# A change to a kernel

A Trainium2 kernel in raw Bass. Each change is traced through the code before it is run; then its result is given, and at the end why.

## The inputs

From the reference program:

~~~python
kernel_name = 'mk_adaln_attn_ffn_d1_seqx_r8_84e520'
~~~

The reference program's inputs, by name, type and shape:

~~~text
x: float32 [32, 32, 512]
itok_B_78_3631: int32 [32]
itok_Bx16_0_63: int32 [32, 16]
itok_B_207_1644: int32 [32]
L0_cond_log_dt: float32 [32]
L0_cond_C: float32 [32, 64, 2]
L0_cond_log_A_real: float32 [32, 64]
L0_cond_A_imag: float32 [32, 64]
L0_cond_D: float32 [32]
L0_attn_w_qkv: float32 [6144, 512]
L0_attn_w_dense: float32 [512, 4096]
L0_cond2_Wq: float32 [4096, 512]
L0_cond2_Wk: float32 [1024, 512]
L0_cond2_Wv: float32 [1024, 512]
L0_cond2_Wo: float32 [512, 4096]
L0_cond2_q_norm_w: float32 [128]
L0_cond2_k_norm_w: float32 [128]
L0_cond2_k_cache: float32 [64, 32, 8, 128]
L0_cond2_v_cache: float32 [64, 32, 8, 128]
L0_ffn_lora_A: float32 [8, 16, 512]
L0_ffn_lora_B: float32 [8, 512, 16]
L0_ffn_W: float32 [512, 512]
L0_ffn_bias: float32 [512]
L0_ffn_lora_weights: float32 [8]
~~~

## The kernel

This version passes the check below. Parts that the changes do not touch are left out, as marked.

~~~python
from contextlib import ExitStack
import numpy as np
import concourse.bass as bass
from concourse import mybir
F32 = mybir.dt.float32
F32R = mybir.dt.float32r
I32 = mybir.dt.int32
ALU = mybir.AluOpType
ACT = mybir.ActivationFunctionType
X = mybir.AxisListType.X
P = 128
B, S, E = 32, 32, 512
TOK = B * S
EC = E // P
TT = TOK // P
HALF = TOK // 2
HQ, HK, D = 32, 8, 128
# ... lines 18 to 43 left out
I_STEPS, J_STEPS = 16, 32
# ... lines 45 to 58 left out
C_COLS = C_RUNPOS + 1
# ... lines 60 to 81 left out
class Chain:
    def __init__(self, eng, sem):
        self.eng, self.sem, self.n = eng, sem, 0
    def __call__(self, instruction):
        self.n += 1
        instruction.then_inc(self.sem, 1)
        self.eng.wait_ge(self.sem, self.n)
# ... lines 89 to 109 left out
class Weights:
    def __init__(self, ctx, nc):
        self.raw = ctx.enter_context(nc.sbuf_tensor("w_raw", [P, 2, EC, 5 * D], F32))
        self.hi = ctx.enter_context(nc.sbuf_tensor("w_hi", [P, 2, EC, 5 * D], F32R))
        self.lo = ctx.enter_context(nc.sbuf_tensor("w_lo", [P, 2, EC, 5 * D], F32R))
HG = 8
GROUPS = S // HG
NA = ANG - 2
TOEP = 7
KERNELS_AFTER = {2: 5, 3: 11}
def ssm_conv(nc, io, cst, x_res, y_hi, y_lo, weights, space):
    with ExitStack() as ctx:
        sb = lambda name, shape, dt=F32: ctx.enter_context(nc.sbuf_tensor(name, shape, dt))
        ps = lambda name, shape: ctx.enter_context(nc.psum_tensor(name, shape, F32))
        sem = lambda name: ctx.enter_context(nc.semaphore(name))
# ... lines 125 to 131 left out
        ang = sb("ang", [P, S, NA])
# ... lines 133 to 189 left out
        def _(sp):
            sp.dma_start(modes[:, :, :].rearrange("p i h -> p (i h)"), io["modes"]).then_inc(modes_in, 16)
            sp.dma_start(cst[:, :], io["cst"]).then_inc(cst_in, 16)
# ... lines 193 to 198 left out
            sp.dma_start(x_res[:, :, :], io["xT"].rearrange("(c p) n -> p c n", p=P)).then_inc(x_in, 16)
# ... lines 200 to 242 left out
        def _(act):
# ... lines 244 to 250 left out
            nc.scalar.activation(step_ang[:, :, :], step_ang[:, :, :], ACT.Sin).then_inc(step_sines_ready, 1)
            def take_kernel(g):
                act.wait_ge(kern_done, g + 1)
                nc.scalar.activation(group(kern, g).rearrange("i h j -> i (h j)"), p_kern[:, g, 0:HG * J_STEPS],
                                     ACT.Copy).then_inc(kern_taken, 1)
            for g in range(GROUPS):
                act.wait_ge(angles_ready, g + 1)
                nc.scalar.activation(group(ang, g), group(ang, g), ACT.Sin).then_inc(sines_ready, 1)
                take_kernel(g)
            act.wait_ge(v_weights_in, 32)
            for q in range(S // 4):
                act.wait_ge(y_ready, q + 1)
                nc.scalar.activation(four_heads(y_hi[:, :, :], q), four_heads(y_flat, q), ACT.Copy).then_inc(hi_ready, 1)
                if q < EC:
                    for n, c in v_pieces(q):
                        nc.scalar.activation(weights.hi[:, n, c, 0:E], weights.raw[:, n, c, 0:E], ACT.Copy).then_inc(v_weights_hi, 1)
# ... lines 267 to 358 left out
        def _(pe):
            def kernels(g):
                pe.wait_ge(coef_ready, g + 1)
                for h in range(HG):
                    last = pe.matmul(p_kern[:, g, h * J_STEPS:(h + 1) * J_STEPS], coef[:, g * HG + h, :],
                                     ang[:, g * HG + h, 2 * I_STEPS:NA], start=True, stop=True)
                last.then_inc(kern_done, 1)
            def convolve(s):
# ... lines 367 to 369 left out
                for d in range(EC):
                    last = pe.matmul(p_conv[:, s // 4 % 2, s % 4, :, :], toep[:, s % TOEP, d * P:(d + 1) * P],
                                     u_rev[:, EC - 1 - d:2 * EC - 1 - d, s, :], start=(d == 0 and s % 4 == 0), stop=(d == EC - 1),
                                     skip_group_check=True)
                last.then_inc(conv_done, 1)
# ... lines 375 to 387 left out
def gqa(nc, io, cst, x_res, y_hi, y_lo, weights, tables):
    with ExitStack() as ctx:
        sb = lambda name, shape, dt=F32: ctx.enter_context(nc.sbuf_tensor(name, shape, dt))
        sem = lambda name: ctx.enter_context(nc.semaphore(name))
        w_raw, w_hi, w_lo = weights.raw[:, 0], weights.hi[:, 0], weights.lo[:, 0]
# ... lines 393 to 398 left out
        v_out = sb("v_out", [P, 2, E])
# ... lines 400 to 407 left out
        w_in = sem("w_in")
# ... lines 409 to 415 left out
        v_stored = [sem(f"v_stored{i}") for i in range(2)]
# ... lines 417 to 442 left out
        v_rows = io["v_attn"].rearrange("(t p) n -> p t n", p=P)
# ... lines 444 to 449 left out
        def _(sp):
            sp.dma_start(w_raw[:, :, 0:E], w_qkv[:, :, 0:E]).then_inc(w_in, 16)
            sp.dma_start(w_raw[:, :, E:5 * D], w_qkv[:, :, HQ * D:HQ * D + D]).then_inc(w_in, 16)
            sp.dma_start(wd_raw[:, :, :], w_dense[:, 0:G, :]).then_inc(wd_in, 16)
            for t in range(VT):
                sp.wait_ge(proj_taken, t + 1)
                sp.dma_start(v_rows[:, t % TT, t // TT * E:(t // TT + 1) * E], v_out[:, t % 2, :]).then_inc(v_stored[t % 2], 16)
            for i in range(2):
                sp.wait_ge(v_stored[i], 16 * VT // 2)
            def body(k, first, last):
                q_col, k_col, v_col = sp.snap(k * (G * D) + G * D), sp.snap(k * D + (HQ + 1) * D), sp.snap(k * D)
                d_row = sp.snap(k * G + G)
                if not first:
                    sp.wait_ge(val_done, 2 * k)
                sp.dma_start(v_nat[:, :, :], v_rows[:, :, bass.ds(v_col, D)]).then_inc(v_in, 16)
                if last:
                    sp.wait_ge(w_lo_ready, EC * HK)
                    sp.dma_start(weights.raw[:, 0, :, 0:E], w_next[:, :, 0:E]).then_inc(w_next_in, 16)
                    sp.wait_ge(wd_lo_ready, G * HK)
                    sp.dma_start(weights.raw[:, 1, :, 0:E], w_next[:, :, E:2 * E]).then_inc(w_next_in, 16)
                else:
                    sp.wait_ge(w_lo_ready, EC * (k + 1))
                    sp.dma_start(w_raw[:, :, 0:E], w_qkv[:, :, bass.ds(q_col, E)]).then_inc(w_in, 16)
                    sp.dma_start(w_raw[:, :, E:5 * D], w_qkv[:, :, bass.ds(k_col, D)]).then_inc(w_in, 16)
                    sp.wait_ge(wd_lo_ready, G * (k + 1))
                    sp.dma_start(wd_raw[:, :, :], w_dense[:, bass.ds(d_row, G), :]).then_inc(wd_in, 16)
# ... lines 476 to 479 left out
        def _(act):
            def split_w(k):
                act.wait_ge(w_in, 32 * k + 32)
                act.wait_ge(proj_done, TT if isinstance(k, int) and k == 0 else k * QT + VT)
                nc.scalar.activation(w_hi[:, :, :], w_raw[:, :, :], ACT.Copy).then_inc(w_hi_ready, 1)
            def split_next():
                act.wait_ge(w_next_in, 16)
                act.wait_ge(proj_done, VT + HK * QT)
                nc.scalar.activation(w_hi[:, :, 0:E], w_raw[:, :, 0:E], ACT.Copy).then_inc(w_hi_ready, 1)
            for t in range(VT):
# ... lines 490 to 492 left out
                if t >= 2:
                    act.wait_ge(v_stored[t % 2], 16 * (t // 2))
                nc.scalar.activation(v_out[:, t % 2, :], p_proj[:, t % 2, :], ACT.Copy).then_inc(proj_taken, 1)
# ... lines 496 to 498 left out
            def split_values(k, hf):
                act.wait_ge(val_done, 2 * k + hf + 1)
                for j in range(4):
                    nc.scalar.activation(pick(o_hi, hf, j), p_val[:, j, :, :].rearrange("p bg (g s) -> p bg g s", s=S),
                                         ACT.Copy).then_inc(o_hi_ready, 1)
            def split_wd(k):
# ... lines 505 to 509 left out
                for c in range(G):
                    nc.scalar.activation(wd_hi[:, c, :], wd_raw[:, c, :], ACT.Copy).then_inc(wd_hi_ready, 1)
            def body(k, first, last):
                for i in range(QT):
                    act.wait_ge(proj_done, k * QT + VT + i + 1)
                    hf, head = i // (G + 1), i % (G + 1)
                    if head < G:
                        to = q_t[:, hf * B // 2:(hf + 1) * B // 2, head, :]
                    else:
                        to = k_t[:, hf * HALF:(hf + 1) * HALF].rearrange("p (b s) -> p b s", s=S)
                    nc.scalar.activation(to, p_proj[:, i % 2, :].rearrange("p (b s) -> p b s", s=S), ACT.Copy).then_inc(proj_taken, 1)
# ... lines 521 to 541 left out
            for i in range(OT):
                act.wait_ge(out_added, (HK - 1) * OT + i + 3)
                at = slice(i // EC * HALF, (i // EC + 1) * HALF)
                nc.scalar.activation(y_hi[:, i % EC, at], x_res[:, i % EC, at], ACT.Copy).then_inc(x_hi_ready, 1)
        @block.vector
        def _(v):
# ... lines 548 to 582 left out
            def split_w(k, c):
# ... lines 584 to 586 left out
                v.tensor_tensor(w_lo[:, c, cols], w_raw[:, c, cols], w_hi[:, c, cols].bitcast(F32), ALU.subtract).then_inc(w_lo_ready, 1)
# ... lines 588 to 628 left out
            def split_x(i):
                v.wait_ge(x_hi_ready, i + 1)
                at = slice(i // EC * HALF, (i // EC + 1) * HALF)
                v.tensor_tensor(y_lo[:, i % EC, at], x_res[:, i % EC, at], y_hi[:, i % EC, at].bitcast(F32), ALU.subtract).then_inc(x_lo_ready, 1)
# ... lines 633 to 638 left out
        def _(pe):
# ... lines 640 to 648 left out
            def product_tile(k, i, between=lambda: None, final=False):
# ... lines 650 to 656 left out
                to = slice(i % EC * P, (i % EC + 1) * P)
# ... lines 658 to 673 left out
            def values(k, hf, first):
                if hf == 0:
                    pe.wait_ge(v_in, 16 * k + 16)
                pe.wait_ge(turned, 2 * k + hf + 1)
                if not (first and hf == 0):
                    pe.wait_ge(o_lo_ready, 8 * k + 4 * hf)
                for n in range(B // 2):
                    bg, j = n // 4, n % 4
                    rows = slice(S * j, S * j + S)
                    mm = pe.matmul(p_val[:, j, bg, :], v_nat[rows, hf * 4 + bg, :], probs_t[rows, hf, bg, :],
                                   start=True, stop=True)
                mm.then_inc(val_done, 1)
# ... lines 686 to 715 left out
def _loop(eng, start, end, body):
    with eng.Fori(start, end) as i:
        body(i)
QKV_CHUNKS = (HQ + 2 * HK) * D // E
LAG = 3
class PageTables:
    def __init__(self, ctx, nc):
        sb = lambda name, shape, dt=F32: ctx.enter_context(nc.sbuf_tensor(name, shape, dt))
# ... lines 724 to 730 left out
        self.keys_0 = sb("keys_0", [P, NPP + 1, HK, S])
        self.own_len = sb("own_len", [P, TT], I32)
        self.norm_w = sb("norm_w", [P, 2, D])
        sem = lambda name: ctx.enter_context(nc.semaphore(name))
        self.table_in = sem("table_in")
# ... lines 736 to 741 stand in the diff
        self.kq_in_0 = sem("kq_in0")
    def page_numbers(self, nc, b):
        return nc.values_load_multi_w_load_instructions(self.pages[0:1, bass.ds(b * NPP, NPP)], engines=(mybir.EngineType.SP,),
                                                        min_val=0, max_val=PAGES - 1,
                                                        skip_runtime_bounds_check_because="make_rows bounds the table on the chip")[1]
    def load_keys(self, sp, numbers, which, keys, done, k_pages):
        for j in which:
            sp.dma_start(keys[:, j, :, :].rearrange("p h s -> p (h s)"),
                         k_pages[bass.ds(numbers[j], 1), :, :].rearrange("o d n -> (o d) n")).then_inc(done, 16)
# ... lines 751 to 762 left out
    def make_rows(self, v, cst):
        v.wait_ge(self.table_in, 32)
        v.tensor_copy(self.len_f[:, :], self.len_i[:, :]).then_inc(self.len_ready, 1)
        v.tensor_scalar(self.pages[:, :], self.pages[:, :], 0, PAGES - 1, ALU.max, ALU.min).then_inc(self.pages_ready, 1)
        v.wait_ge(self.pages_ready, 1)
        v.tensor_copy(self.pages_f[:, :], self.pages[:, :]).then_inc(self.pages_ready, 1)
        v.wait_ge(self.pages_ready, 2)
        pages = self.pages_f[:, :].rearrange("p (b n) -> p b n", b=B)
        v.tensor_tensor(pages, pages, bc(cst[:, C_RUNPAGE:C_RUNPAGE + NPP], 1, [P, B, NPP]), ALU.mult).then_inc(self.pages_ready, 1)
        v.wait_ge(self.pages_ready, 3)
        v.tensor_reduce(self.rows_f[:, :, :], self.pages_f[:, :].rearrange("p (b g n) -> p b g n", b=B, g=GATHERS), X, ALU.add).then_inc(self.pages_ready, 1)
        v.wait_ge(self.pages_ready, 4)
        v.tensor_scalar(self.rows[:, :, :], self.rows_f[:, :, :], float(PSIZE // RUN), cst[:, C_RUNPOS:C_RUNPOS + 1],
                        ALU.mult, ALU.add).then_inc(self.rows_ready, 1)
def cached_qkv(nc, io, cst, x_res, x_hi, x_lo, weights, tables):
    with ExitStack() as ctx:
        sb = lambda name, shape, dt=F32: ctx.enter_context(nc.sbuf_tensor(name, shape, dt))
        sem = lambda name: ctx.enter_context(nc.semaphore(name))
        w_raw, w_hi, w_lo = (a[:, :, :, 0:E] for a in (weights.raw, weights.hi, weights.lo))
        len_i, norm_w = tables.own_len, tables.norm_w
        pos = sb("pos", [P, TT])
        quarter = sb("quarter", [P, 2])
        ang = sb("ang3", [P, 2, TT, D // 2])
        turns = sb("turns3", [P, 2, TT, D // 2])
        rot = sb("rot", [P, 2, 2, TT, D])
        squares = sb("squares", [P, 4, 4])
        rms = sb("rms", [P, 4, 4])
        eps = sb("eps", [P, 1])
        inv_rms = sb("inv_rms", [P, 4, 4])
        squared = sb("squared", [P, 4, D])
        part_a = sb("part_a", [P, 4, 4, D])
        part_b = sb("part_b", [P, 4, 4, D])
        stage = x_res[:, 2:4, :].rearrange("p c (i b h s) -> p (c i) b h s", i=2, b=4, h=4)
        v_out = sb("v3_out", [P, 2, E])
        p_tile = ctx.enter_context(nc.psum_tensor("p_tile", [P, 4, E], F32))
        p_turn = ctx.enter_context(nc.psum_tensor("p_turn", [P, 2, 4, P], F32))
        ident = cst[:, C_ID:C_ID + P]
        len_in = tables.own_in
        x_kept = sem("x_kept")
        w_in = [sem(f"w3_in{i}") for i in range(2)]
        step_s = sem("rot_step")
        angles3 = sem("angles3")
        sines3 = sem("sines3")
        hi_piece = sem("hi_piece")
# ... lines 807 to 813 stand in the diff
        rotated = sem("rotated")
        turned = sem("turned3")
        staged = sem("staged")
        stored = tables.qk_stored
        w_all = io["w_vkq_t"].rearrange("(c p) n -> p c n", p=P)
        v_rows = io["v_new"].rearrange("(t p) n -> p t n", p=P)
# ... lines 820 to 827 stand in the diff
            def load_w(n, slot, col):
# ... lines 829 to 880 stand in the diff
                elif u == 0:
                    act.wait_ge(x_kept, 16 * EC)
                nc.scalar.activation(stage[:, i % 4, :, :, :].rearrange("p b h s -> p h b s"),
# ... lines 884 to 944 stand in the diff
            step(v.memset(eps[:, :], EPS))
            step(v.memset(quarter[:, 0:1], 0.25))
            step(v.memset(quarter[:, 1:2], 0.0))
            for f in range(2):
                step(v.tensor_tensor(ang[:, f, :, :], bc(pos[:, :], 2, [P, TT, D // 2]),
                                     bc(cst[:, C_INVF:C_INVF + D // 2], 1, [P, TT, D // 2]), ALU.mult))
# ... lines 951 to 959 stand in the diff
                        w = bc(norm_w[:, which, at], 1, [P, TT, D // 2])
# ... lines 961 to 967 stand in the diff
                v.wait_ge(inv_ready, u + 1)
                if not (isinstance(u, int) and u < 4):
                    v.wait_ge(turned, u - 3)
                for h in range(4):
                    inv = inv_rms[:, i % 4, h:h + 1]
                    head = p_tile[:, i % 4, h * D:(h + 1) * D]
                    v.scalar_tensor_tensor(out=part_a[:, i % 4, h, :], in0=head, scalar=inv, in1=rot[:, key, 0, i % TT, :],
                                           op0=ALU.mult, op1=ALU.mult)
# ... lines 976 to 988 stand in the diff
                t = m * PAIR + i
                if i % TT == 0 and not (isinstance(t, int) and t == 0):
                    pe.wait_ge(lo_piece, (2 * m + i // TT) * EC)
                if not (isinstance(t, int) and t < 4):
                    pe.wait_ge(tile_taken, t - 3)
                rows = slice(i % TT * P, (i % TT + 1) * P)
                for c in range(EC):
                    mm = three_pass(pe, p_tile[:, i % 4, :], x_hi[:, c, rows], x_lo[:, c, rows],
# ... lines 997 to 1022 stand in the diff
        self.hi = ctx.enter_context(nc.sbuf_tensor("wo_hi", [P, 2, G, E], F32R))
        self.lo = ctx.enter_context(nc.sbuf_tensor("wo_lo", [P, 2, G, E], F32R))
        self.out_stored = [ctx.enter_context(nc.semaphore(f"out_stored{i}")) for i in range(2)]
        self.head_0 = ctx.enter_context(nc.sbuf_tensor("o_head_0", [P, B, G * S], F32))
        self.p_val = ctx.enter_context(nc.psum_tensor("p4_val", [P, 4, E], F32))
# ... lines 1028 to 1039 left out
    def take_values(self, nc, act, outs, slot, after):
        act.wait_ge(self.new_done, after + 1)
        nc.scalar.activation(outs[:, slot, :].rearrange("p (f h n) -> p f h n", f=2, h=4),
                             self.p_val[:, :, 0:2 * P].rearrange("p h (f n) -> p f h n", f=2), ACT.Copy).then_inc(self.out_ready, 1)
# ... lines 1044 to 1046 left out
def cached_attention(nc, io, cst, x_res, wo, tables):
    with ExitStack() as ctx:
        sb = lambda name, shape, dt=F32: ctx.enter_context(nc.sbuf_tensor(name, shape, dt))
        sem = lambda name: ctx.enter_context(nc.semaphore(name))
# ... lines 1051 to 1060 left out
        probs = sb("probs4", [P, 8, KEYS])
# ... lines 1062 to 1073 left out
        kq_in = (tables.kq_in_0, sem("kq_in1"))
# ... lines 1075 to 1119 left out
        def _(sp):
# ... lines 1121 to 1124 left out
            def body(m, first):
                for slot in range(2):
                    b = 2 * m + slot
                    done = kq_in[slot]
                    if first and slot == 1:
                        for i in range(4):
                            sp.wait_ge(tables.qk_stored[i], QK_STORES)
                    if not (first and slot == 0):
                        numbers = tables.page_numbers(nc, b)
                    if not first:
                        sp.wait_ge(k_lo_ready, (b - 1) * SPLITS)
                    if not (first and slot == 0):
                        tables.load_new(sp, b, queries[:, slot, :], keys[slot], done, qk)
                        tables.load_keys(sp, numbers, range(NPP), keys[slot], done, k_pages)
# ... lines 1139 to 1144 stand in the diff
            _loop(sp, 1, B // 2, lambda m: body(m, False))
            sp.dma_start(wo.raw[:, :, :, :], io["w_o_t"][0:2 * G * P, :].rearrange("(s g p) n -> p s g n", s=2, p=P)).then_inc(wo_in, 16)
            store(B // 2 - 1, 0)
        @block.gpsimd
        def _(pool):
            v_flat = v_pages.rearrange("o (t r) n -> (o t) (r n)", r=RUN)
            def gather(to, rows, source, done):
                pool.indirect_dma_start(to, None, source, bass.IndirectOffsetOnAxis(ap=rows, axis=0)).then_inc(done, 16)
# ... lines 1153 to 1156 left out
            def body(m, first):
                for slot in range(2):
                    b = 2 * m + slot
                    if not first:
                        pool.wait_ge(val_done, (b - 1) * HK)
                    if not (first and slot == 0):
                        row = pool.snap(b) if not first else b
                        if not first:
                            hold_wait(0)
                        nc.gpsimd.tensor_copy(rows_now[:, slot, :], rows[:, bass.ds(row, 1), :].rearrange("p o n -> p (o n)")).then_inc(rows_placed, 1)
                        pool.wait_ge(rows_placed, b + 1)
                        hold_wait(1)
                    for n in range(GATHERS):
                        gather(vals[:, slot, n, :], rows_now[:, slot, n:n + 1], v_flat, vals_gathered[slot])
# ... lines 1171 to 1178 left out
        def _(act):
            def split_hi(m, i):
                r = m * RB + i
                slot, k = i // HK, i % HK
                if k == 0:
                    return
                if k == 1:
                    act.wait_ge(kq_in[slot], LOADS * m + LOADS)
                if not (isinstance(r, int) and r < 2):
                    act.wait_ge(scores_done, r - 1)
                if k in QUERY_AT:
                    nc.scalar.activation(q_hi[:, slot, QUERY_AT[k]], queries[:, slot, QUERY_AT[k]], ACT.Copy).then_inc(q_hi_ready, 1)
                nc.scalar.activation(k_hi[:, i % 2, :].rearrange("p (n s) -> p n s", s=S), keys[slot][:, :, k, :], ACT.Copy).then_inc(k_hi_ready, 1)
# ... lines 1192 to 1196 left out
            def take_turned(m, i):
# ... lines 1198 to 1201 left out
                nc.scalar.activation(probs_t[:, i % 2, :, :], p_turn[:, :, :], ACT.Copy).then_inc(turned_taken, 1)
            def gather_new(m, i):
                if i % NEW == NEW - 1:
# ... lines 1205 to 1209 left out
                    nc.scalar.activation(probs_n[:, q % 2, :, :], probs[:, q % 2 * NEW:(q % 2 + 1) * NEW, CACHE:KEYS],
                                         ACT.Copy).then_inc(new_gathered, 1)
            def take_turned_new(m, q):
# ... lines 1213 to 1216 left out
                nc.scalar.activation(probs_nt[:, q % 2, :], p_val[:, 0, (2 + q % 2) * P:(3 + q % 2) * P], ACT.Copy).then_inc(new_taken, 1)
            def take_values(m, slot):
                if not (isinstance(m, int) and m == 0):
                    act.wait_ge(out_stored[slot], 32 * m)
                wo.take_values(nc, act, outs, slot, 2 * m + slot)
            def late(m, i):
# ... lines 1223 to 1228 left out
            def body(m, first):
                for i in range(RB):
                    split_hi(m, i)
                    step_of(m, i - 4, first, gather_new)
                    step_of(m, i - 5, first, late)
                    step_of(m, i - 2, first, exponent)
                    step_of(m, i - 6, first, later)
            body(0, True)
            _loop(act, 1, B // 2, lambda m: body(m, False))
            for i in range(RB, RB + 6):
# ... lines 1239 to 1246 left out
                if RB < i <= RB + G:
                    act.wait_ge(wo_in, 16)
                    nc.scalar.activation(wo.hi[:, 0, i - RB - 1, :], wo.raw[:, 0, i - RB - 1, :], ACT.Copy).then_inc(wo_hi_ready, 1)
        @block.vector
        def _(v):
            v.memset(pool_carrier[:, :], 1.0).then_inc(carrier_ready, 1)
            v.wait_ge(tables.len_ready, 1)
# ... lines 1254 to 1257 left out
            def split_lo(m, i):
                slot, k = i // HK, i % HK
                if k == 0:
                    return
                if k in QUERY_AT:
                    v.wait_ge(q_hi_ready, 4 * m + 2 * slot + (1 if k == 1 else 2))
                    v.tensor_tensor(q_lo[:, slot, QUERY_AT[k]], queries[:, slot, QUERY_AT[k]],
                                    q_hi[:, slot, QUERY_AT[k]].bitcast(F32), ALU.subtract).then_inc(q_lo_ready, 1)
                v.wait_ge(k_hi_ready, splits_to(m, i))
                v.tensor_tensor(k_lo[:, i % 2, :].rearrange("p (n s) -> p n s", s=S), keys[slot][:, :, k, :],
                                k_hi[:, i % 2, :].rearrange("p (n s) -> p n s", s=S).bitcast(F32), ALU.subtract).then_inc(k_lo_ready, 1)
# ... lines 1269 to 1286 left out
            def body(m, first):
                for i in range(RB):
                    step_of(m, i - 2, first, mask_scores)
                    split_lo(m, i)
                    step_of(m, i - 3, first, normalise)
                    if i % HK == 0:
                        make_mask(m, i // HK)
# ... lines 1294 to 1308 left out
        def _(pe):
# ... lines 1310 to 1344 left out
            def values(m, i):
# ... lines 1346 to 1366 left out
            def body(m, first):
                for i in range(RB):
                    scores(m, i)
                    step_of(m, i - 3, first, transposes)
                    step_of(m, i - 4, first, values)
# ... lines 1372 to 1376 left out
def output_ffn(nc, io, x_res, wo):
    with ExitStack() as ctx:
        sb = lambda name, shape, dt=F32: ctx.enter_context(nc.sbuf_tensor(name, shape, dt))
        sem = lambda name: ctx.enter_context(nc.semaphore(name))
# ... lines 1381 to 1384 left out
        w_raw, w_hi, w_lo = wo.raw, wo.hi, wo.lo
# ... lines 1386 to 1394 left out
        w_in = [sem(f"w5_in{i}") for i in range(2)]
# ... lines 1396 to 1414 left out
        PAIRS = HK // 2
# ... lines 1416 to 1424 left out
        def _(sp):
# ... lines 1426 to 1430 left out
            for to, name in ((lora_a[:, :], "lora_a"), (lora_b[:, :], "lora_b_t")):
                sp.dma_start(to, io[name]).then_inc(ffn_in, 16)
# ... lines 1433 to 1436 left out
            def body(m, first, last):
                for slot in range(2):
                    k = 2 * m + slot
                    oc, wr = sp.snap(k * P + 2 * P), sp.snap(k * G + 2 * G)
                    if not (first and slot == 0):
                        sp.wait_ge(w_lo_ready, k)
                    sp.dma_start(w_raw[:, slot, :, :], w_o[:, bass.ds(wr, G), :]).then_inc(w_in[slot], 16)
                    sp.wait_ge(o_lo_ready, 2 * k + 1)
                    sp.dma_start(o_raw[slot][:, :, :], o_all[:, :, bass.ds(oc, P)]).then_inc(o_in[slot], 16)
            body(0, True, False)
            sp.dma_start(x_res[:, :, :], io["x_mid"].rearrange("(c p) n -> p c n", p=P)).then_inc(x_back, 16)
            _loop(sp, 1, PAIRS - 1, lambda m: body(m, False, False))
            rows = io["out_t"].rearrange("(c p) n -> p c n", p=P)
            for i in range(OT):
                sp.wait_ge(final_ready, i + 1)
                sp.dma_start(rows[:, i % EC, tokens[i // EC]], x_res[:, i % EC, tokens[i // EC]]).then_inc(final_out, 16)
            sp.wait_ge(final_out, 16 * OT)
        @block.scalar
        def _(act):
            def body(m, first, last):
                for slot in range(2):
                    k = 2 * m + slot
                    start = first and slot == 0
                    if not first:
                        act.wait_ge(w_in[slot], 16 * m)
# ... lines 1462 to 1464 left out
                    if not start:
                        nc.scalar.activation(w_hi[:, slot, :, :], w_raw[:, slot, :, :], ACT.Copy).then_inc(w_hi_ready, 1)
                        act.wait_ge(o_in[slot], 16 * (m + slot))
                    for hf in range(2):
# ... lines 1469 to 1475 left out
                        nc.scalar.activation(o_hi[:, halves[hf], :], o_raw[slot][:, halves[hf], :], ACT.Copy).then_inc(o_hi_ready, 1)
# ... lines 1477 to 1481 left out
            nc.scalar.activation(w_hi[:, 0, :, :], w_ffn[:, :, :], ACT.Copy).then_inc(ffn_hi_ready, 1)
            for i in range(OT):
# ... lines 1484 to 1486 left out
                nc.scalar.activation(y_part(o_hi, i), y3[:, i % EC, tokens[i // EC]], ACT.Copy).then_inc(y_hi_ready, 1)
        @block.gpsimd
        def _(pool):
            def split_lo(m, slot):
                pool.wait_ge(w_hi_ready, 2 * m + slot)
                nc.gpsimd.tensor_tensor(w_lo[:, slot, :, :], w_raw[:, slot, :, :], w_hi[:, slot, :, :].bitcast(F32),
                                        ALU.subtract).then_inc(w_lo_ready, 1)
            def body(m):
                for slot in range(2):
                    split_lo(m, slot)
# ... lines 1497 to 1499 left out
        def _(v):
# ... lines 1501 to 1513 left out
            def body(m, first, last):
                for slot in range(2):
                    k = 2 * m + slot
                    for i in range(OT):
# ... lines 1518 to 1525 left out
                        if last and slot == 1:
                            if i < EC:
                                v.wait_ge(ffn_hi_ready, 1)
                                v.tensor_tensor(w_lo[:, 0, i, :], w_ffn[:, i, :], w_hi[:, 0, i, :].bitcast(F32), ALU.subtract).then_inc(ffn_lo_ready, 1)
# ... lines 1530 to 1551 left out
        def _(pe):
            def body(m, first, last):
                for slot in range(2):
# ... lines 1555 to 1557 left out
                    for i in range(OT):
# ... lines 1559 to 1562 left out
                        to = slice(i % EC * P, (i % EC + 1) * P)
# ... lines 1564 to 1581 left out
            for i in range(OT):
# ... lines 1583 to 1587 left out
                for c in range(EC):
                    to = slice(i % EC * P, (i % EC + 1) * P)
                    mm = three_pass(pe, p_out[:, i % 4, :], w_hi[:, 0, c, to], w_lo[:, 0, c, to],
                                    y_part(o_hi, i // EC * EC + c), y_part(o_lo, i // EC * EC + c), c == 0, c == EC - 1)
                mm.then_inc(ffn_done, 1)
def layouts(inputs):
    def lay(a):
        return np.ascontiguousarray(a)
    x = np.asarray(inputs["x"])
# ... lines 1597 to 1602 stand in the diff
        "length": lay(inputs["itok_B_78_3631"]),
        "modes": lay(np.concatenate([np.stack([np.broadcast_to(np.asarray(inputs["L0_cond_log_dt"])[None, :], (N_MODES, S)),
                                               np.asarray(inputs["L0_cond_log_A_real"]).T, np.asarray(inputs["L0_cond_A_imag"]).T,
                                               c[..., 0].T, c[..., 1].T], axis=1).reshape(N_MODES, 5 * S)] * 2)),
# ... lines 1607 to 1613 stand in the diff
        "k_norm": lay(inputs["L0_cond2_k_norm_w"]),
        "k_pages": lay(np.asarray(inputs["L0_cond2_k_cache"]).transpose(0, 3, 2, 1).reshape(PAGES, D, HK * PSIZE)),
        "v_pages": lay(np.asarray(inputs["L0_cond2_v_cache"]).reshape(PAGES, PSIZE, HK * D)),
        "w_o_t": lay(np.asarray(inputs["L0_cond2_Wo"]).T),
        "lora_a": lay(np.asarray(inputs["L0_ffn_lora_A"]).reshape(LORA_N * RANK, E)),
        "lora_b_t": lay(np.asarray(inputs["L0_ffn_lora_B"]).transpose(0, 2, 1).reshape(LORA_N * RANK, E)),
        "lora_w": lay(inputs["L0_ffn_lora_weights"]),
        "w_ffn_t": lay(np.asarray(inputs["L0_ffn_W"]).T),
        "bias": lay(inputs["L0_ffn_bias"]),
        "cst": constants(),
    }
def build(nc, io):
    io["kpad"] = nc.dram_tensor("kpad", (S * (P + E),), F32, kind="Internal").ap()
    io["v_attn"] = nc.dram_tensor("v_attn", (TOK, HK * D), F32, kind="Internal").ap()
    io["v_new"] = nc.dram_tensor("v_new", (TOK, HK * D), F32, kind="Internal").ap()
    io["qk_new"] = nc.dram_tensor("qk_new", (B, D, (HK + HQ) * S), F32, kind="Internal").ap()
    io["x_mid"] = nc.dram_tensor("x_mid", (E, TOK), F32, kind="Internal").ap()
    io["o_new"] = nc.dram_tensor("o_new", (B, D, HQ * S), F32, kind="Internal").ap()
    with ExitStack() as ctx:
        cst = ctx.enter_context(nc.sbuf_tensor("cst", [P, C_COLS], F32))
        x_res = ctx.enter_context(nc.sbuf_tensor("x_res", [P, EC, TOK], F32))
        tables = PageTables(ctx, nc)
        with ExitStack() as ctx2:
            y_hi = ctx2.enter_context(nc.sbuf_tensor("y_hi", [P, EC, TOK], F32R))
            y_lo = ctx2.enter_context(nc.sbuf_tensor("y_lo", [P, EC, TOK], F32R))
            weights = Weights(ctx2, nc)
            ssm_conv(nc, io, cst, x_res, y_hi, y_lo, weights, tables.keys_0)
            gqa(nc, io, cst, x_res, y_hi, y_lo, weights, tables)
            cached_qkv(nc, io, cst, x_res, y_hi, y_lo, weights, tables)
        wo = OutputWeights(ctx, nc)
        cached_attention(nc, io, cst, x_res, wo, tables)
        output_ffn(nc, io, x_res, wo)
def kernel(**inputs):
    import concourse.bacc as bacc
    from concourse.bass_utils import run_bass_kernel_spmd
    nc = bacc.Bacc("TRN2", target_bir_lowering=False, num_devices=1)
    arrays, io = {}, {}
    for name, a in layouts(inputs).items():
        arrays[f"in_{name}"] = a
        io[name] = nc.dram_tensor(f"in_{name}", a.shape, mybir.dt.from_np(a.dtype), kind="ExternalInput").ap()
    io["out_t"] = nc.dram_tensor("out_t", (E, TOK), F32, kind="ExternalOutput").ap()
    build(nc, io)
    r = run_bass_kernel_spmd(nc, [arrays], core_ids=[0])
    return np.ascontiguousarray(r.results[0]["out_t"].T).reshape(B, S, E)
~~~

## The check

Each version is built for the chip and then run in the instruction-level simulator with its race detector on. The run must end, and the outputs must be finite and agree with the reference within bounds. A version can fail by a data race, a semaphore race, a deadlock, NaN or inf, wrong values, a read of memory that it has not written, or a refusal by the build. The simulator fills memory that was never written with NaN and refuses most reads of bytes that still belong to an earlier tile.

## Change 1, to the kernel above

~~~diff
--- before.py
+++ after.py
@@ -736,6 +736,7 @@
         self.len_ready = sem("len_ready")
         self.own_in = sem("own_in")
         self.qk_stored = [sem(f"qk_stored{i}") for i in range(4)]
+        self.v_stored = [sem(f"v3_stored{i}") for i in range(2)]
         self.pages_ready = sem("pages_ready")
         self.rows_ready = sem("rows_ready")
         self.rows_placed = sem("rows_placed")
@@ -807,7 +808,7 @@
         lo_piece = sem("lo_piece")
         tile_done = sem("tile_done")
         tile_taken = sem("tile_taken")
-        v_stored = [sem(f"v3_stored{i}") for i in range(2)]
+        v_stored = tables.v_stored
         squares_ready = sem("squares_ready")
         rms_ready = sem("rms_ready")
         inv_ready = sem("inv_ready")
@@ -820,8 +821,10 @@
         qk = io["qk_new"]
         PAIR = 2 * TT
         PAIRS = QKV_CHUNKS // 2
-        pairs = lambda body, eng: (body(1, True, False), _loop(eng, 2, PAIRS - 1, lambda m: body(m, False, False)),
-                                   body(PAIRS - 1, False, True))
+        TURNED = (QKV_CHUNKS - 2) * TT
+        pairs = lambda body, eng: (body(0, True, False), body(1, False, False),
+                                   _loop(eng, 2, PAIRS - 1, lambda m: body(m, False, False)), body(PAIRS - 1, False, True))
+        values = lambda i, first, last: first and i < TT or last and i >= TT
         block = ctx.enter_context(nc.Block())
         @block.sync
         def _(sp):
@@ -829,52 +832,52 @@
                 if not (isinstance(n, int) and n == 2):
                     sp.wait_ge(lo_piece, (n - 2) * EC)
                 sp.dma_start(w_raw[:, slot, :, :], w_all[:, :, bass.ds(col, E)]).then_inc(w_in[slot], 16)
-            for t in range(PAIR):
-                if t % TT == 4:
-                    load_w(t // TT + 2, t // TT, (t // TT + 2) * E)
-                sp.wait_ge(tile_taken, t + 1)
-                sp.dma_start(v_rows[:, t % TT, t // TT * E:(t // TT + 1) * E], v_out[:, t % 2, :]).then_inc(v_stored[t % 2], 16)
-                if t % 2 == 1 and t < TT:
-                    c = t // 2
-                    sp.dma_start(io["x_mid"].rearrange("(c p) n -> p c n", p=P)[:, c, :], x_res[:, c, :]).then_inc(x_kept, 16)
+            def store_values(w, i):
+                sp.wait_ge(tile_taken, w // TT * TURNED + w + 1)
+                sp.dma_start(v_rows[:, i % TT, w // TT * E:(w // TT + 1) * E], v_out[:, i % 2, :]).then_inc(v_stored[i % 2], 16)
             def body(m, first, last):
                 cols = [sp.snap((2 * m + 2 + i) * E) for i in range(2)]
-                to = [sp.snap((2 * m - 2 + i) * P) for i in range(2)]
-                for i in range(PAIR):
+                to = [sp.snap((2 * m - 1 + i) * P) if not (first and i == 0) else None for i in range(2)]
+                late = [TT - LAG + i // 2 if i % 2 == 0 else TT + i // 2 for i in range(2 * LAG)]
+                order = [*range(TT - LAG), *late, *range(TT + LAG, PAIR)] if last else range(PAIR)
+                for i in order:
                     if i % TT == EC + 1 and not last:
                         load_w(2 * m + 2 + i // TT, i // TT, cols[i // TT])
-                    sp.wait_ge(staged, (m - 1) * PAIR + i + 1)
+                    if values(i, first, last):
+                        store_values(i, i)
+                        if first and i % 2 == 1:
+                            c = i // 2
+                            sp.dma_start(io["x_mid"].rearrange("(c p) n -> p c n", p=P)[:, c, :], x_res[:, c, :]).then_inc(x_kept, 16)
+                        continue
+                    sp.wait_ge(staged, m * PAIR + i - TT + 1)
                     b0 = i % TT * 4
                     sp.dma_start(qk[b0:b0 + 4, :, bass.ds(to[i // TT], P)].rearrange("b d n -> d b n"),
                                  stage[:, i % 4, :, :, :].rearrange("d b h s -> d b (h s)")).then_inc(stored[i % 4], 16)
-                    if last and i == TT + 3:
+                    if last and i == 3:
                         sp.wait_ge(x_kept, 16 * EC)
-                        sp.wait_ge(stored[0], 16 * ((m - 1) * PAIR // 4 + TT // 4 + 1))
+                        sp.wait_ge(stored[0], 16 * ((m * PAIR - TT) // 4 + 1))
                         tables.load_new(sp, 0, x_res[:, 0, :], tables.keys_0, tables.kq_in_0, qk)
-            body(1, True, False)
+            body(0, True, False)
+            body(1, False, False)
             _loop(sp, 2, PAIRS - 1, lambda m: body(m, False, False))
             sp.wait_ge(tables.pages_ready, 1)
             tables.load_keys(sp, tables.page_numbers(nc, 0), range(NPP), tables.keys_0, tables.kq_in_0, io["k_pages"])
             body(PAIRS - 1, False, True)
-            for i in range(2):
-                sp.wait_ge(v_stored[i], 16 * PAIR // 2)
         @block.scalar
         def _(act):
-            for t in range(PAIR):
-                if t == TT:
-                    act.wait_ge(angles3, 1)
-                    nc.scalar.activation(ang[:, :, :, :], ang[:, :, :, :], ACT.Sin).then_inc(sines3, 1)
-                act.wait_ge(tile_done, t + 1)
-                if t >= 2:
-                    act.wait_ge(v_stored[t % 2], 16 * (t // 2))
-                nc.scalar.activation(v_out[:, t % 2, :], p_tile[:, t % 4, :], ACT.Copy).then_inc(tile_taken, 1)
+            def take_values(w, i):
+                if w == TT:
+                    act.wait_ge(tile_taken, TT + TURNED)
+                if w >= 2:
+                    act.wait_ge(v_stored[i % 2], 16 * (w // 2))
+                nc.scalar.activation(v_out[:, i % 2, :], p_tile[:, i % 4, :], ACT.Copy).then_inc(tile_taken, 1)
             def split_hi(n, slot, c):
                 if c == 0:
                     act.wait_ge(w_in[slot], 8 * (n - slot))
                     act.wait_ge(tile_done, (n - 1) * TT)
                 nc.scalar.activation(w_hi[:, slot, c, :], w_raw[:, slot, c, :], ACT.Copy).then_inc(hi_piece, 1)
             def put(m, i):
-                u = (m - 1) * PAIR + i
+                u = m * PAIR + i - TT
                 act.wait_ge(turned, u + 1)
                 if not (isinstance(u, int) and u < 4):
                     act.wait_ge(stored[i % 4], 4 * (u - i % 4))
@@ -884,61 +887,60 @@
                                      p_turn[:, i % 2, :, :].rearrange("p h (b s) -> p h b s", s=S), ACT.Copy).then_inc(staged, 1)
             def body(m, first, last):
                 for i in range(PAIR):
+                    if first and i == EC:
+                        act.wait_ge(angles3, 1)
+                        nc.scalar.activation(ang[:, :, :, :], ang[:, :, :, :], ACT.Sin).then_inc(sines3, 1)
                     act.wait_ge(tile_done, m * PAIR + i + 1)
+                    if values(i, first, last):
+                        if last and i - LAG < TT:
+                            put(m, i - LAG)
+                        take_values(i, i)
+                        continue
                     for h in range(4):
                         ins = nc.scalar.activation(squared[:, h, :], p_tile[:, i % 4, h * D:(h + 1) * D], ACT.Square,
                                                    accum_out=squares[:, i % 4, h:h + 1])
                     ins.then_inc(squares_ready, 1)
-                    act.wait_ge(squares_ready, (m - 1) * PAIR + i + 1)
+                    act.wait_ge(squares_ready, m * PAIR + i - TT + 1)
                     nc.scalar.activation(rms[:, i % 4, :], squares[:, i % 4, :], ACT.Sqrt, bias=eps[:, :], scale=1.0 / D).then_inc(rms_ready, 1)
-                    if i >= LAG:
+                    if i >= LAG + TT or not first and i >= LAG:
                         put(m, i - LAG)
                     elif not first:
                         put(m - 1, PAIR + i - LAG)
-                    if 1 <= i % TT <= EC and not (last and i >= TT):
+                    if 1 <= i % TT <= EC:
                         split_hi(2 * m + 1 + i // TT, (1 + i // TT) % 2, i % TT - 1)
             pairs(body, act)
-            for i in range(PAIR - LAG, PAIR):
-                put(PAIRS - 1, i)
         @block.gpsimd
         def _(pool):
             def split_lo(n, slot, c):
                 pool.wait_ge(hi_piece, (n - 1) * EC + c + 1)
                 nc.gpsimd.tensor_tensor(w_lo[:, slot, c, :], w_raw[:, slot, c, :], w_hi[:, slot, c, :].bitcast(F32),
                                         ALU.subtract).then_inc(lo_piece, 1)
-            for n in range(1, 3):
-                for c in range(EC):
-                    split_lo(n, n % 2, c)
+            for c in range(EC):
+                split_lo(1, 1, c)
             def rotate(m, i):
                 pool.wait_ge(tile_taken, m * PAIR + i + 1)
                 nc.gpsimd.tensor_tensor(part_a[:, i % 4, :, :], part_a[:, i % 4, :, :], part_b[:, i % 4, :, :],
                                         ALU.add).then_inc(rotated, 1)
             def tiles(m, first, last):
                 for i in range(PAIR):
-                    if i >= 1:
+                    if 1 <= i <= TT and not first or i > TT and not last:
                         rotate(m, i - 1)
-                    elif not first:
+                    elif i == 0 and not first:
                         rotate(m - 1, PAIR - 1)
-                    if 1 <= i % TT <= EC and not (last and i >= TT):
+                    if 1 <= i % TT <= EC and not values(i, first, last):
                         split_lo(2 * m + 1 + i // TT, (1 + i // TT) % 2, i % TT - 1)
-            tiles(1, True, False)
+            tiles(0, True, False)
+            tiles(1, False, False)
             _loop(pool, 2, PAIRS - 1, lambda m: tiles(m, False, False))
             pool.wait_ge(tables.rows_ready, 1)
             nc.gpsimd.tensor_copy(tables.rows_now[:, 0, :], tables.rows[:, 0, :]).then_inc(tables.rows_placed, 1)
             pool.wait_ge(tables.rows_placed, 1)
             tiles(PAIRS - 1, False, True)
-            rotate(PAIRS - 1, PAIR - 1)
         @block.vector
         def _(v):
             step = Chain(v, step_s)
-            def split_hi(n, slot, c):
-                if c == 0 and n == 2:
-                    v.wait_ge(w_in[slot], 16)
-                    v.wait_ge(tile_done, TT)
-                v.tensor_copy(w_hi[:, slot, c, :], w_raw[:, slot, c, :]).then_inc(hi_piece, 1)
             for c in range(EC):
-                split_hi(1, 1, c)
-            tables.make_rows(v, cst)
+                v.tensor_copy(w_hi[:, 1, c, :], w_raw[:, 1, c, :]).then_inc(hi_piece, 1)
             v.wait_ge(len_in, 16 * 6)
             step(v.tensor_copy(pos[:, :], len_i[:, :]))
             step(v.tensor_scalar(pos[:, :], pos[:, :], cst[:, C_SPOS:C_SPOS + 1], None, ALU.add))
@@ -951,9 +953,10 @@
             flat = lambda a: a[:, :, :, :].rearrange("p f t d -> p f (t d)")
             reduce_angle(step, v, flat(ang), flat(turns), bc(quarter[:, :], 2, [P, 2, TT * D // 2]))
             v.engine_nop().then_inc(angles3, 1)
+            tables.make_rows(v, cst)
             step(v.tensor_scalar(norm_w[:, 0, :], norm_w[:, 0, :], -SCALE, None, ALU.mult))
             v.wait_ge(sines3, 1)
-            for which in range(2):
+            for which in (1, 0):
                 for f in range(2):
                     for hf in range(2):
                         at = slice(hf * D // 2, (hf + 1) * D // 2)
@@ -961,7 +964,7 @@
                         step(v.tensor_tensor(rot[:, which, f, :, at], ang[:, f, :, :], w, ALU.mult))
                 step(v.tensor_scalar(rot[:, which, 1, :, D // 2:D], rot[:, which, 1, :, D // 2:D], -1.0, None, ALU.mult))
             def scale_and_rotate(m, i, key):
-                u = (m - 1) * PAIR + i
+                u = m * PAIR + i - TT
                 halves = lambda a: a.rearrange("p (f d) -> p f d", f=2)
                 v.wait_ge(rms_ready, u + 1)
                 v.reciprocal(inv_rms[:, i % 4, :], rms[:, i % 4, :]).then_inc(inv_ready, 1)
@@ -976,13 +979,11 @@
                     ins = v.scalar_tensor_tensor(out=halves(part_b[:, i % 4, h, :])[:, ::-1, :], in0=halves(head), scalar=inv,
                                                  in1=halves(rot[:, key, 1, i % TT, :]), op0=ALU.mult, op1=ALU.mult)
                 ins.then_inc(tile_taken, 1)
-            def tiles(m, key):
+            def tiles(m, first, last):
                 for i in range(PAIR):
-                    scale_and_rotate(m, i, key)
-            for c in range(EC):
-                split_hi(2, 0, c)
-            tiles(1, 1)
-            _loop(v, 2, PAIRS, lambda m: tiles(m, 0))
+                    if not values(i, first, last):
+                        scale_and_rotate(m, i, 1 if first or isinstance(m, int) and m == 1 and i < TT else 0)
+            pairs(tiles, v)
         @block.tensor
         def _(pe):
             def project(m, i):
@@ -997,26 +998,21 @@
                                     w_hi[:, i // TT, c, :], w_lo[:, i // TT, c, :], c == 0, c == EC - 1)
                 mm.then_inc(tile_done, 1)
             def turn(m, i):
-                u = (m - 1) * PAIR + i
+                u = m * PAIR + i - TT
                 pe.wait_ge(rotated, u + 1)
                 if not (isinstance(u, int) and u < 2):
                     pe.wait_ge(staged, u - 1)
                 for h in range(4):
                     mm = pe.transpose(p_turn[:, i % 2, h, :], part_a[:, i % 4, h, :], ident)
                 mm.then_inc(turned, 1)
-            for i in range(PAIR):
-                project(0, i)
             def body(m, first, last):
                 for i in range(PAIR):
                     project(m, i)
-                    if i >= LAG:
+                    if i >= LAG and not values(i - LAG, first, last):
                         turn(m, i - LAG)
-                    elif not first:
+                    elif i < LAG and not first:
                         turn(m - 1, PAIR + i - LAG)
-            body(1, True, False)
-            _loop(pe, 2, PAIRS, lambda m: body(m, False, False))
-            for i in range(PAIR - LAG, PAIR):
-                turn(PAIRS - 1, i)
+            pairs(body, pe)
 class OutputWeights:
     def __init__(self, ctx, nc):
         self.raw = ctx.enter_context(nc.sbuf_tensor("wo_raw", [P, 2, G, E], F32))
@@ -1139,6 +1135,9 @@
                     row = sp.snap(b * S)
                     if not first:
                         store(m - 1, slot)
+                    if first and slot == 0:
+                        for i in range(2):
+                            sp.wait_ge(tables.v_stored[i], 16 * TT)
                     new = v_new[bass.ds(row, S), :].rearrange("t (q h d) -> h t q d", h=NEW, d=D)
                     sp.dma_start(vals_new[:, slot, :, :].rearrange("p q d -> p (q d)"), new).then_inc(v_new_in[slot], 16)
             body(0, True)
@@ -1597,6 +1596,7 @@
     u = x.transpose(2, 1, 0).reshape(EC, P, S * B)[:, ::-1]
     wqkv = np.asarray(inputs["L0_attn_w_qkv"]).T
     c = np.asarray(inputs["L0_cond_C"])
+    wv = np.asarray(inputs["L0_cond2_Wv"])
     return {
         "xT": lay(x.reshape(TOK, E).T),
         "u_rev": lay(u.reshape(E, S * B)),
@@ -1607,7 +1607,7 @@
         "D": lay(inputs["L0_cond_D"]),
         "w_qkv_t": lay(wqkv),
         "w_dense_t": lay(np.asarray(inputs["L0_attn_w_dense"]).T),
-        "w_vkq_t": lay(np.concatenate([inputs["L0_cond2_Wv"], inputs["L0_cond2_Wk"], inputs["L0_cond2_Wq"]]).T),
+        "w_vkq_t": lay(np.concatenate([wv[:E], inputs["L0_cond2_Wk"], inputs["L0_cond2_Wq"], wv[E:]]).T),
         "cache_len": lay(inputs["itok_B_207_1644"]),
         "block_table": lay(np.asarray(inputs["itok_Bx16_0_63"]).reshape(B * NPP)),
         "q_norm": lay(inputs["L0_cond2_q_norm_w"]),
~~~

### Trace

**Step 1. Inventory, in diff order.**
- `PageTables` gains `v_stored` (two semaphores), and `cached_qkv` aliases it.
- `TURNED` and `values` are new, and `pairs` is redefined. The chunk order becomes V0, K, K, Q×8, V1.
- SP: `store_values`, new `to` columns, an `order` for the last pair, and no final `v_stored` wait.
- ACT: `take_values`, `put` with u shifted, Sin at i == 4, no tail.
- Pool: `split_lo` and `rotate` schedules. DVE: `make_rows` later, rot order (1, 0), new `key`.
- PE: `project`/`turn` through `pairs`.
- `cached_attention` SP waits for `tables.v_stored[i]` at 128. The host layout splits `wv` at E.

**Step 2. Constants.** TT = 8, EC = 4, PAIR = 16, QKV_CHUNKS = 48·128/512 = 12, PAIRS = 6, LAG = 3, TURNED = 80. Tiles t = 0..95. Tiles 0..7 and 88..95 are V, and u = t − 8 = 0..79 are turned. `wv` has HK·D = 1024 rows, so `wv[:E]` and `wv[E:]` are one chunk each. Store columns are w//8·512 = 0 and 512. `to` = (2m−1+i)·128 gives 0 for chunk 1 and 9·128 for chunk 10, inside 1280. `to[0]` is None only for m = 0, whose i < 8 takes the `continue`. Layout agrees.

**Step 3. Weights.** Does every chunk get its split?
- Chunk 1: DVE copies it (hi_piece 1..4) and Pool does `split_lo(1, 1, c)` (lo_piece 1..4). PE at t = 8 waits for 4.
- Chunk 2: SP loads at m = 0, i = 5. ACT at i = 9..12 waits `w_in[0]` ≥ 16 and `tile_done` ≥ 8. Pool splits at the same i, because `not values` holds only for i ≥ 8.
- Middle, m = 3: loads 8 and 9, splits 7 and 8.
- Last: load 11 at m = 4, i = 13; split at m = 5, i = 1..4 with `w_in[1]` ≥ 8·10 = 80, five loads of 16. PE wants lo_piece 44 = 11·4.
- There is no chunk 12 on either engine: ACT leaves by `continue`, Pool by `values`.
- Could ACT's fifth hi_piece overtake DVE's four? ACT has waited for tile_done 10, which needs lo_piece 4, which needs hi_piece 4. Ordered.

**Step 4. `tile_taken`, incremented by two engines.** ACT gives 1..8, DVE 9..88, ACT 89..96. DVE's first needs `rms_ready` 1, issued behind ACT's eight copies on a FIFO engine. At w = 8, ACT waits 8 + 80 = 88. PE's t − 3 frees slot i % 4: t = 91 waits 88, t = 92 waits 89. SP's w = 8 waits 80 + 8 + 1 = 89. The thresholds match their owners.

**Step 5. Rotation and turns.** Pool: m = 0 rotates 8..14 at i = 9..15; m = 1 takes (0,15) at i = 0, then (1,0..14). The last pair takes (4,15), then (5,0..7) at i = 1..8, and stops. That is 80 rotations. PE: m = 0 turns 8..12 at i = 11..15, m = 1 begins with 13..15, and the last turns 0..7 at i = 3..10. ACT puts match: m = 0, i = 11..15; last, i = 3..7 by the ordinary branch and i = 8..10 by `if last and i - LAG < TT`. The removed tails have nothing left to do.

**Step 6. Does the last pair deadlock?** SP order is 0..4, 5, 8, 6, 9, 7, 10, 11..15. ACT at i = 8 waits turned 78; PE turns (5,5) after project 88, needing tile_taken 85. Then ACT waits 88, which DVE gives after turned 76. `turn(5,7)` needs staged 78, from `put(5,5)`. `put(5,6)` and `put(5,7)` need stores u = 74 and 75, issued at SP i = 2 and 3. SP's wait at i = 3 is 16·(72//4+1) = 304, the nineteenth `stored[0]`, u = 72, already issued. ACT and SP use the same interleave, so no cycle forms.

**Step 7. Staging and value buffers.** `stored[i%4]` ≥ 4(u − i%4) is 16 per previous store, since u and i agree mod 4. `u == 0` still waits `x_kept`, whose four stores sit at m = 0, i = 1, 3, 5, 7, before any staged wait. `take_values` w = 8 waits `v_stored[0]` ≥ 64, the four even stores; w = 15 waits 112, seven odd ones. Both are exact.

**Step 8. DVE setup.** ACT waits `angles3` at i = 4, and DVE needs nothing from ACT before it. `eps` is memset earlier, before ACT's first Sqrt at i = 8. `make_rows` now runs while ACT takes sines and touches neither `ang` nor `rot`. SP's `pages_ready` and Pool's `rows_ready` waits are before pair 5, long after. Key: m = 0 gives 1, m = 1 with i < 8 gives 1, the rest 0, so exactly the K chunks 1 and 2. `rot` slots are independent of order.

**Step 9. The moved final wait.** The removed lines held SP until both `v_stored` reached their total. Readers of `v_new` now follow `sp.wait_ge(tables.v_stored[i], 16 * TT)` = 128 = 8 stores, before the first `new` load on the same issuer. DRAM is covered, and the semaphores outlive `cached_qkv`.

Is SBUF covered? `v3_out` is released with the context while stores 14 and 15 may still be reading it, and `stage` lies in `x_res` but `v_out` does not. Relative to the tables' end, it sits at 94208 (y and weights) + about 43.2 KB, near 137450..141550. After it, `wo` takes 3·16384 + 16384 = 65536, so an attention buffer about 72 KB in may cover it. Buffers ordered after the new wait include `vals_new` and slot-1 keys, loaded later by SP. Slot-0 and slot-1 gathers and early splits have no such wait printed. The allocations at 1051 to 1073 are mostly left out, so which buffer lies there cannot be formed. This is a real exposure, unresolved.

**Step 10. Weighing.** Counts, slots, layout and the last-pair interleave all close. The riskiest access is the tail of `v_out` read by DMA across the phase boundary. For DRAM the 128 wait closes it; for SBUF the printed lines do not show an overlap with an unordered writer. The forecast is a pass, with a data race as the main alternative.

Verdict before the run: it passes the check (chance of passing: 62 in 100).

### Result

The version failed with a data race.

~~~text
RaceCondition: Single-core race (core 0)
WRITE(probs4) without proper synchronization with prior op READ(v3_out) that updates v3_stored0 to 128, but this WRITE only waited on v3_stored0 >= 112. The prior op is SDMA packets on HWDGE queue of SP (qSPDynamicHW) engines 0,1,2,3,4,5,6,7,8,9,10,11,12,13,14,15 (#229 on engine 0).
Prior Instruction I-3517 :  SP DMACopy wait:S[tile_taken]>=95 out=[dt.float32@v_new_set+786944:[[1024, 128], [1, 512]]] in=[dt.float32@v3_out_set:[[1024, 128], [1, 512]]] queue=qSPDynamicHW mode=Copy oob_is_err=True cce_op=AluOpType.bypass single_packet=False ant_dge_precooked=True  update:S[v3_stored0]+=16
Current Instruction I-7216 : DVE TENSOR_TENSOR_REDUCE_ADD_MIN out=[dt.float32@probs4_set:[[4352, 128], [1, 544]], dt.float32@low_set:[[4, 128], [1, 1]]] in=[dt.float32@p4_score_set+224:[[1536, 128], [1, 544]], dt.float32@mask_set:[[1088, 128], [1, 544]], 300000000000000000000000000000000000000, 1] isa_opcode=174 verify=True op_name=TENSOR_TENSOR_REDUCE_ADD_MIN rd1_en=True subdim=0 shape=CustomDveShape.TTSS imm2=0.0 row=1 perf_max=0 stateful=False 
~~~

## Trying a fix

Step 9 found this exposure: `v3_out` is freed while tail stores read it. Here DVE's `probs4` write meets the tile 94 store, which takes `v3_stored0` to 128; only 112 was awaited. The wait deleted at the end of SP's block must return, covering both slots and every later writer.

~~~diff
--- before.py
+++ after.py
@@ -864,4 +864,6 @@
             tables.load_keys(sp, tables.page_numbers(nc, 0), range(NPP), tables.keys_0, tables.kq_in_0, io["k_pages"])
             body(PAIRS - 1, False, True)
+            for i in range(2):
+                sp.wait_ge(v_stored[i], 16 * TT)
         @block.scalar
         def _(act):
~~~

Each slot gets four stores from each V chunk, so eight increments of 16 make 128 and the wait can end. SP then reaches the block's end only after both slots are read, as in the passing version, before any engine reuses `v3_out`. The new chunk order and semaphores stay; the attention wait becomes redundant but harmless. A second fault later in attention could still show, though the traced counts close. Chance of passing: 90 in 100.

The patched version passed the check.

The pass confirms that waiting for 128 on both slots before the block ends closes the race; the patched version was not run on a chip. It adds more order than needed: every engine's attention work now follows the last value stores, so that overlap, part of the change, is given up. The first try's "must return" is too strong: a DVE wait for both counts before its first `probs4` write would order the reported pair.

## Why change 1 failed

The DMA page of the Trainium skill gives the rule: only the full completion count shows that a DMA has finished. Before the change, the closing `sp.wait_ge(v_stored[i], 16 * PAIR // 2)` supplied it before the buffer was released. That `probs4` lies on bytes of `v3_out` comes from the report, since the lines that place it are partly left out. A chip has no such order either, so `v_new` could receive the masked scores that DVE writes to `probs4`. Whether the timing would hit is not run.

The trace in hindsight. Step 9 reached the place and left it open. It saw that `sp.wait_ge(tables.v_stored[i], 16 * TT)` sits on SP, then listed loads, gathers and "early splits", never DVE's writes of attention results. Step 10 turned an "unresolved" exposure into a pass.

Its sums recount correctly: `v3_out` begins near 94208 + 43244 = 137452, and `wo` with `head_0` takes 65536, leaving about 72 KB of attention buffers before it. The question should have been which engines' first writes to bytes that may have been `v3_out` are ordered behind the wait for 128. Printed code shows that wait on SP alone, while ACT, DVE and Pool also write attention's SBUF buffers.

Step 7 had even computed the shortfall for the odd buffer: ACT's last wait, at w = 15, is for 112 of 128. The even buffer's last wait, at w = 14, is also for 112. The patched version passed with the 128 wait back ahead of the block's end. An unclosed release of a buffer with DMA reads in flight warranted a forecast of failure by a data race. The deciding counts in steps 4, 6 and 7 hold.

To carry over. When a final wait for DMA stores is moved past the release of their SBUF source, check separately the readers of the DRAM destination and every engine that may write the reused source bytes. A wait on one issuing engine covers only what is ordered behind it.
